# A change to a kernel

A Trainium2 kernel in Tile. Each change is traced through the code before it is run; then its result is given, and at the end why.

## The inputs

The reference program's inputs, by name, type and shape:

~~~text
L0_attn_x: float32 [16, 512, 128]
L0_attn_W_DKV: float32 [128, 32]
L0_attn_W_UK: float32 [32, 128]
L0_attn_W_UV: float32 [32, 128]
L0_attn_W_UQ: float32 [128, 128]
L0_attn_W_O: float32 [128, 128]
L0_ffn_wqkv: float32 [2, 128, 1536]
L0_ffn_q_scale: float32 [2, 64]
L0_ffn_k_scale: float32 [2, 64]
L0_ffn_wo: float32 [2, 512, 128]
L0_ffn_ln_g: float32 [2, 128]
L0_ffn_ln_b: float32 [2, 128]
L0_ffn_w1: float32 [2, 128, 682]
L0_ffn_b1: float32 [2, 682]
L0_ffn_w2: float32 [2, 341, 128]
L0_ffn_b2: float32 [2, 128]
L0_c: float32 [16, 128]
L0_wmod: float32 [128, 768]
~~~

## The kernel

This version passes the check below. Parts that the changes do not touch are left out, as marked.

~~~python
from contextlib import ExitStack
import concourse.bass as bass
import concourse.tile as tile
from concourse import bass_utils, mybir
from concourse.masks import make_identity
from concourse._compat import with_exitstack
F32 = mybir.dt.float32
I32 = mybir.dt.int32
F32R = mybir.dt.float32r
BF = mybir.dt.bfloat16
AF = mybir.ActivationFunctionType
ALU = mybir.AluOpType
AX = mybir.AxisListType
PSUM = bass.MemoryType.PSUM
DRAM = bass.MemoryType.DRAM
NEG = -1.0e30
EPS = 1.0e-5
PT0, PT1, PT2 = (3, 3, 2)
TB, TF, TV = (-3.3, (1.02, 1.4, 2.1), 0.84)
TO = (2.3, 1.75)
TA = (-8.0, -7.4, -7.0, -6.6, -6.0, -5.8, -5.4)
TX, TG, TS = (-12.0, -6.0, (-4.5, -3.3))
TD = (6.6, 7.7, 7.9, 8.5, 9.5, 9.9, 10.3, 11.1)
# ... lines 24 to 33 stand in the diff
MTL = (-8.0, -6.5)
UA, UC, UM = (8.3, 8.033, 6.3)
GA, GM, GL = (0.037, 2.139, 0.75)
FB = (2, 2, 2, 2, 3, 6, 5, 4)
BK = (3, 2, 2)
EC = (0, 0, 0, 0, 0, 0, 0, 0, 0, 0, 0, 0, 0)
class Plan:
    def __init__(self):
        self.steps = []
    def due(self, t, steps, dt=0.0):
        for i, f in enumerate(steps):
            self.steps.append((t + i * dt, len(self.steps), f))
    def run(self):
        for _, _, f in sorted(self.steps, key=lambda x: x[:2]):
            f()
def lazy(make, n):
    made = []
    def step(i):
        def f():
            if not made:
                made.append(make())
                assert len(made[0]) == n
            made[0][i]()
        return f
    return [step(i) for i in range(n)]
@with_exitstack
def kernel_body(
    ctx: ExitStack,
    tc: tile.TileContext,
# ... lines 63 to 82 left out
):
    nc = tc.nc
    B, T, D = x.shape
# ... lines 86 to 92 left out
    NB = T // 128
    ASC = 1.0 / (HD ** 0.5)
    QKS = 8.0
    const = ctx.enter_context(tc.tile_pool(name="const", bufs=1))
# ... lines 97 to 114 left out
                f()
            return later["e"][:, i, :]
        return bank(tag, BK[2])
    def copy(i, dst, src):
        (nc.scalar.copy, nc.vector.tensor_copy, nc.gpsimd.tensor_copy)[EC[i]](dst, src)
    def ps_s():
        return bank("s", BK[0])
    EXP_SET = "natural_log_exp_and_others"
    table = {"exp": None, "gelu": None}
    def act(kind, *a, **k):
        other = table["gelu" if kind == "exp" else "exp"]
        if kind == "exp" and table["set"] != "exp":
            pre = nc.scalar.preload_act_table_set(EXP_SET)
            if other is not None:
                after(pre, other)
            table["pre"] = pre
        table["set"] = kind
        ins = nc.scalar.activation(*a, **k)
        if kind == "exp":
            after(ins, table["pre"])
        elif other is not None:
            after(ins, other)
        table[kind] = ins
        return ins
    def after(ins, first):
        tc.add_manual_dep(
            ins.ins,
            first.ins.name,
            mybir.DependencyInfo(mybir.DependencyClass.NoSync, mybir.DependencyReason.DATA),
# ... lines 144 to 149 stand in the diff
        def s0():
            act("exp", t, v, AF.Ln)
            act("exp", y, t, AF.Exp, scale=-0.5)
        def s1():
            eng.tensor_tensor(t, y, y, ALU.mult)
        def s2():
            eng.scalar_tensor_tensor(t, t, -0.5, v, ALU.mult, ALU.mult)
        def s3():
            eng.scalar_tensor_tensor(y, t, 1.5, y, ALU.add, ALU.mult)
        def s2p():
            eng.tensor_tensor(t, t, v, ALU.mult)
            eng.tensor_scalar(t, t, -0.5, 1.5, ALU.mult, ALU.add)
        def s3p():
            eng.tensor_tensor(y, y, t, ALU.mult)
        return y, [s0, s1] + ([s2p, s3p] if eng is nc.gpsimd else [s2, s3])
    ident = const.tile([128, 128], F32, name="ident")
    make_identity(nc, ident)
    identb = const.tile([128, 128], BF, name="identb")
    nc.vector.tensor_copy(identb, ident)
    idm = const.tile([128, 2, 128], BF, name="idm")
    maskd = const.tile([128, 2, 128], BF, name="maskd")
    nc.gpsimd.memset(idm, 0.0)
    nc.gpsimd.memset(maskd, 0.0)
    for half in range(2):
        for a in range(2):
            v = idm[64 * half : 64 * half + 64, a, :]
            nc.gpsimd.affine_select(
                v, v, pattern=[[-1, 128]], compare_op=ALU.not_equal, fill=1.0, base=64 * a, channel_multiplier=1
            )
            v = maskd[64 * half : 64 * half + 64, a, :]
# ... lines 180 to 183 left out
    for first in (False, True):
        m = const.tile([128, 128], BF, name=f"maskl{int(first)}")
        nc.gpsimd.memset(m, 0.0)
        for half in range(2):
            mh = m[64 * half : 64 * half + 64]
            nc.gpsimd.affine_select(
                mh, mh, pattern=[[1, 128]], compare_op=ALU.is_ge, fill=-NEG, base=0, channel_multiplier=-1
            )
            nc.gpsimd.affine_select(
                mh, mh, pattern=[[-1, 128]], compare_op=ALU.is_ge, fill=-NEG, base=64, channel_multiplier=1
            )
        if first:
# ... lines 196 to 199 left out
    ys = const.tile([128, B, T + 1], F32, name="ys")
    nc.vector.memset(ys[64:128, :, 0:1], 0.0)
    mod = const.tile([128, 5, B], F32, name="mod")
    x1d = dram.tile([B * NB, 128, D], F32, name="x1d")
    wts = ctx.enter_context(tc.tile_pool(name="wts", bufs=1))
    weights = [{} for _ in range(DEPTH)]
    def load(other=False, **k):
        if other:
            return nc.scalar.dma_start(**k)
        return tc.keep_in_program_order(nc.sync.dma_start(**k))
    def split(src, shape, name):
        hi = wts.tile(shape, F32R, tag=name + "h", name=name + "h")
        lo = wts.tile(shape, F32R, tag=name + "l", name=name + "l")
        tc.keep_in_program_order(nc.scalar.copy(hi, src))
        tc.keep_in_program_order(nc.gpsimd.tensor_tensor(lo, src, hi.bitcast(F32), ALU.subtract))
        return hi, lo
    def stage(shape):
        t = wts.tile([128, 3 * INNER], F32, tag="stage", name="stage")
# ... lines 218 to 222 left out
    def weights_attn(l):
# ... lines 224 to 241 left out
        def g3():
            k_ = st_["qk"][:, 1, :]
            tc.keep_in_program_order(nc.gpsimd.tensor_scalar(k_, k_, -QKS, None, ALU.mult))
            tab = W["tab"] = wts.tile([128, NB, 4, LD], F32, tag="tab", name="tab")
            for j in range(4):
                tc.keep_in_program_order(
# ... lines 248 to 300 left out
    tl = tl_stack.enter_context(tc.tile_pool(name="tl", bufs=1))
    at = at_stack.enter_context(tc.tile_pool(name="at", bufs=1, side="right"))
# ... lines 303 to 306 left out
    gad = dram.tile([B, D], F32, name="gad")
# ... lines 308 to 313 left out
    c_sb = pp.tile([B, D], F32, name="c_sb")
# ... lines 315 to 326 left out
    scT = pp.tile([128, B], F32, name="scT")
    def prep_silu():
        e = pp.tile([B, D], F32, name="e")
# ... lines 330 to 334 left out
        nc.tensor.transpose(p[:, :B], e, ident[:B, :B])
        nc.vector.tensor_copy(scT, p[:, :B])
    def prep_mod(j0, j1):
        p = bank("m", BK[2])
        for j in range(j0, j1):
            ch = (1, 0, 4, 3, 5)[j]
            nc.tensor.matmul(
                p[:, j * B : (j + 1) * B], lhsT=wm[:, ch * D : (ch + 1) * D], rhs=scT, start=True, stop=True
            )
        nc.vector.tensor_copy(
            mod[:, j0:j1], p[:, j0 * B : j1 * B].rearrange("p (j b) -> p j b", j=j1 - j0)
# ... lines 346 to 353 left out
    def prep_k():
        p = bank("m", BK[2])
        nc.tensor.transpose(p[:NL, :128], wd, ident)
# ... lines 357 to 370 left out
    def prep_gates():
        gt = pp.tile([128, B], F32, name="gt")
        gs = pp.tile([128, B], F32, name="gs")
# ... lines 374 to 376 left out
        nc.tensor.matmul(p[:B, :D], lhsT=scT, rhs=wm[:, 2 * D : 3 * D], start=True, stop=True)
        ga = pp.tile([B, D], F32, name="ga")
        g0 = pp.tile([B, D], F32, name="g0")
        g1 = pp.tile([B, D], F32, name="g1")
        nc.vector.tensor_copy(g0, p[:B, :D])
# ... lines 382 to 405 left out
    def lnorm(src, dst, pool=False):
# ... lines 407 to 409 left out
        for n in range(NB):
            i_ = nc.vector.bn_stats(s6[:, n, :], src[:, n, :])
            if n == 0:
                tc.keep_in_program_order(i_)
# ... lines 414 to 416 left out
        rs, nwt = rsqrt_steps(tl, ve, [128, NB], "rs", nc.vector)
        for f in nwt:
            f()
        if pool:
            nc.gpsimd.tensor_tensor(dst, src, mv[:, :, 0:1].to_broadcast([128, NB, D]), ALU.subtract)
            nc.gpsimd.tensor_tensor(dst, dst, rs.unsqueeze(2).to_broadcast([128, NB, D]), ALU.mult)
            return
        for n in range(NB):
            nc.vector.tensor_scalar(
                dst[:, n, :], src[:, n, :], mv[:, n, 0:1], rs[:, n : n + 1], ALU.subtract, ALU.mult
            )
    def stage_a(b):
# ... lines 429 to 432 left out
        def a2():
            p = bank("m", BK[2])
            for n in range(NB):
                nc.tensor.transpose(p[:, n * 128 : (n + 1) * 128], s["xn"][:, n, :], ident)
# ... lines 437 to 440 left out
            def f():
                p = bank("m", BK[2])
                nc.tensor.matmul(p, lhsT=w, rhs=s["h"], start=True, stop=True)
                sp = at.tile([128, 3, T], BF, tag=key, bufs=2, name=key)
                rest = nc.vector if b == 0 else nc.gpsimd
                r = at.tile([128, T], F32, tag="spl", bufs=2, name="spl")
                copy(0, sp[:, 0, :], p)
                nc.vector.tensor_tensor(r, p, sp[:, 0, :], ALU.subtract)
                copy(1, sp[:, 1, :], r)
                rest.tensor_tensor(sp[:, 2, :], r, sp[:, 1, :], ALU.subtract)
                s[key] = sp
            return f
        def put(key):
            def f():
                sp = s[key]
                d = dram.tile([6, HD, NH, T], BF, tag=key + "d", bufs=3, name=key + "d")
                for o, n, part in ((0, 3, 0), (3, 2, 1), (5, 1, 2)):
                    src = sp[:, 0:n] if key == "kd" else sp[:, part : part + 1].to_broadcast([128, n, T])
                    load(b == 0 and key == "kd", out=d[o : o + n].rearrange("s d h t -> (d h) s t"), in_=src)
                s[key] = d
            return f
# ... lines 462 to 476 left out
        return [a1, a2, proj(wqp, "qd"), proj(wkp, "kd"), vproj, put("qd"), put("kd")]
    def load_stack(i):
        b, half = divmod(i, 2)
        for par in range(2):
            rows = slice(64 * par, 64 * par + R0)
            hs = slice(8 * par + 4 * half, 8 * par + 4 * half + 4)
# ... lines 483 to 515 left out
            def f():
                if hp == 0:
                    s["mx", g] = at.tile([128, NB, 4], F32, tag="mx", bufs=2, name="mx")
                p = two_banks()
                for par in range(2):
                    mm(p, 0, hp, par, 3)
                mmax(s["mx", g][:, 3, hp::2], p)
            return f
        def b20(hp):
            def f():
                p = two_banks()
                for par in range(2):
                    mm(p, 0, hp, par, 2)
                for par in range(2):
                    mm(p, 384, hp, par, 0)
                mx = s["mx", g]
                mmax(mx[:, 2, hp::2], p[:, :, 0:384])
                mmax(mx[:, 0, hp::2], p[:, :, 384:512])
# ... lines 534 to 570 left out
    def stage_c(u):
# ... lines 572 to 591 left out
            def f():
                pt = at.tile([128, 2, 512], F32, tag="pt0", bufs=PT0, name="pt0")
                p = two_banks()
                for par in range(2):
                    mm(p, 0, 0, hp, par)
                    pts[2 * par + hp, 0] = pt[:, par, :]
                act("exp", pt, p, AF.Exp, scale=ASC)
                zero(pt[:, :, 0:128], 2)
            return f
        def c1(hp):
            def f():
                pt = at.tile([128, 2, 512], F32, tag="pt1", bufs=PT1, name="pt1")
                p = two_banks()
                for kb, off in ((1, 0), (3, 384)):
                    for par in range(2):
                        mm(p, off, kb, hp, par)
                for par in range(2):
                    pts[2 * par + hp, 1] = pt[:, par, :]
                act("exp", pt, p, AF.Exp, scale=ASC)
                for off in (0, 384):
                    zero(pt[:, :, off : off + 128], 2)
# ... lines 613 to 622 left out
        def avk(kb):
            def f():
                if kb == 0:
                    pts["p"] = bank("m", BK[2])
                p = pts["p"]
                seg, off, n = SEG[kb]
                for hl in range(4):
                    h = 8 * (hl // 2) + 2 * g + hl % 2
                    mm_ = nc.tensor.matmul(
                        p[32 * hl : 32 * hl + 32, kb * 128 : T],
                        lhsT=va[:, kb, h * 9 : h * 9 + 32],
                        rhs=pts[hl, seg][:, off : off + n],
                        start=(kb == 0),
                        stop=(kb == 2),
                        skip_group_check=True,
                    )
                    if hl == 0:
                        tc.keep_in_program_order(mm_)
                if kb == 2:
                    if g % 2 == 0:
                        s["o"] = tl.tile([128, 2, T], F32, tag="o", bufs=2, name="o")
                    copy(3, s["o"][:, g % 2, :], p)
            return f
        def put():
            if g == 0:
                s["od"] = dram.tile([NH, HD + 1, T], F32, tag="od", bufs=2, name="od")
            if g % 2 == 0:
                return
            od = s["od"].rearrange("(r k j h) e t -> r k h e j t", r=2, k=2, j=2)
            for hl in range(4):
                load(out=od[hl // 2, g // 2, hl % 2], in_=s["o"][32 * hl : 32 * hl + HD + 1])
        return [c0(0), c0(1), c1(0), c1(1), c2] + [avk(kb) for kb in (0, 1, 3, 2)] + [put]
    def stage_d(b):
# ... lines 656 to 661 left out
        def d1r():
            tc.keep_in_program_order(nc.vector.reciprocal(s["rd"], s["rd"]))
# ... lines 664 to 672 left out
        def d2():
            tc.keep_in_program_order(nc.gpsimd.tensor_tensor(s["ctx"], s["ctx"], s["rb"], ALU.mult))
            s["cT"] = s["ctx"]
        def d3():
            p = bank("m", BK[2])
            for n in range(NB):
                i_ = nc.tensor.matmul(
                    p[:, n * 128 : (n + 1) * 128],
                    lhsT=s["cT"][:, n * 128 : (n + 1) * 128],
                    rhs=s["wog"],
                    start=True,
                    stop=True,
                )
                if n == 0:
                    tc.keep_in_program_order(i_)
            xf = s["x"].rearrange("p n d -> p (n d)")
            nc.vector.tensor_tensor(xf, p, xf, ALU.add)
            s["xn2"] = tl.tile([128, NB, D], F32, tag="xn", bufs=2, name="xn2")
            lnorm(s["x"], s["xn2"], True)
        def d3w():
            load(out=x1d[b * NB : (b + 1) * NB].rearrange("n p d -> p n d"), in_=s["x"])
        def d4():
            p = bank("m", BK[2])
            for n in range(NB):
                nc.tensor.transpose(p[:, n * 128 : (n + 1) * 128], s["xn2"][:, n, :], ident)
            nc.scalar.activation(
                ys[0:64, b, 0:T], p[0:64], AF.Identity, scale=mod[0:64, 2, b : b + 1], bias=mod[0:64, 3, b : b + 1]
            )
            nc.scalar.activation(
                ys[64:128, b, 1 : T + 1],
                p[64:128],
                AF.Identity,
                scale=mod[64:128, 2, b : b + 1],
                bias=mod[64:128, 3, b : b + 1],
            )
            del st[b]
# ... lines 709 to 717 stand in the diff
    FOUR = {"qT": ("wk", 2), "kT": ("wk", 2), "v1": ("wk", 2), "oh": ("wo", 1), "ol": ("wo", 1)}
    def flat(tag):
        return pool["wk"].tile([128, T], F32, tag=tag, bufs=FLAT[tag], name=tag)
    def four(tag):
        where, bufs = FOUR[tag]
        return pool[where].tile([128, 4, T], F32, tag=tag, bufs=bufs, name=tag)
    def small(tag, shape, bufs):
        return pool["wk"].tile(shape, F32, tag=tag, bufs=bufs, name=tag)
    def open_wk():
        at_stack.close()
        pair_stack.close()
        later["ps"] = ctx.enter_context(tc.tile_pool(name="pl", bufs=1, space=PSUM))
        later["e"] = later["ps"].tile([128, 2, 512], F32, name="ps_e")
        pool["wk"] = ctx.enter_context(tc.tile_pool(name="wk", bufs=1, side="right"))
    def open_wo():
        tl_stack.close()
        pool["wo"] = ctx.enter_context(tc.tile_pool(name="wo", bufs=1))
        pool["v2"] = []
        for i in range(2):
            v_ = pool["wo"].tile([128, NB, INNER], F32, name=f"v2_{i}")
            nc.gpsimd.memset(v_[0:64, 0, :], 0.0)
            pool["v2"].append(v_)
    def proj_steps(l, b):
        W = weights[l]
        s = sl[l, b] = {}
        y = ys[:, b, 0:T]
        def p0():
            hh = flat("hh").bitcast(F32R)
            hl = flat("hl").bitcast(F32R)
            copy(4, hh, y)
            nc.gpsimd.tensor_tensor(hl, y, hh.bitcast(F32), ALU.subtract)
            s["h"] = hh, hl
            s["q"] = four("qT")
            s["k"] = four("kT")
            s["v1"] = four("v1")
        def pair(n0):
            loc = {}
            def mm(n, j):
                cols = slice(n * 128, (n + 1) * 128)
                def f():
                    hh, hl = s["h"]
# ... lines 759 to 767 stand in the diff
                    if "ss" not in loc:
                        loc["ss"] = small("ss", [128, 2, 2, LH], 2)
                    pv = p.rearrange("p (h d) -> p h d", d=LD)
                    sq = flat("sq").rearrange("p (h d) -> p h d", d=LD)
                    nc.scalar.activation(sq, pv, AF.Square)
                    t1 = flat("t1").rearrange("p (h d) -> p h d", d=LD)
                    t2 = flat("t2").rearrange("p (h d) -> p h d", d=LD)
                    for k, t in enumerate((t1, t2)):
                        nc.vector.tensor_tensor(
                            t,
                            pv,
                            W["tab"][:, n, 2 * j + k, :].unsqueeze(1).to_broadcast([128, LH, LD]),
                            ALU.mult,
                        )
                    nc.vector.tensor_reduce(loc["ss"][:, n - n0, j, :], sq, AX.X, ALU.add)
                    r = flat("r").rearrange("p (h d) -> p h d", d=LD)
                    nc.gpsimd.tensor_tensor(
                        r.rearrange("p h (x d) -> p h x d", x=2),
                        t1.rearrange("p h (x d) -> p h x d", x=2),
                        t2.rearrange("p h (x d) -> p h x d", x=2)[:, :, ::-1, :],
                        ALU.add,
                    )
                    loc["r", n, j] = r
                return f
            def norm():
                ss = loc["ss"]
                nc.gpsimd.tensor_scalar(ss, ss, 1.0e-24, None, ALU.max)
                rk, nwt = rsqrt_steps(pool["wk"], ss, [128, 2, 2, LH], "rk", nc.gpsimd, 5)
                for f in nwt:
                    f()
                for n in (n0, n0 + 1):
                    s["rq", n] = rk[:, n - n0, 0, :]
                loc["rk"] = rk
            def kn(n):
                def f():
                    r = loc["r", n, 1]
                    nc.gpsimd.tensor_tensor(
                        r, r, loc["rk"][:, n - n0, 1, :].unsqueeze(2).to_broadcast([128, LH, LD]), ALU.mult
                    )
                return f
            def tr(n, j):
                def f():
# ... lines 810 to 816 stand in the diff
                        6 + j,
                        s["qk"[j]][:, :, n * 128 : (n + 1) * 128],
                        p.rearrange("p (c t) -> p c t", c=4),
                    )
                return f
            steps = []
            for n in (n0, n0 + 1):
                steps += [mm(n, 0), mm(n, 1), mm(n, 2), tr(n, 0)]
            return steps + [norm, kn(n0), kn(n0 + 1), tr(n0, 1), tr(n0 + 1, 1)]
        def shift_v():
            nc.sync.dma_start(out=pool["v2"][b % 2][64:128], in_=s["v1"][0:64])
            nc.sync.dma_start(out=pool["v2"][b % 2][0:64, 1:NB], in_=s["v1"][64:128, 0 : NB - 1])
        steps = [p0]
        for n in range(0, NB, 2):
            steps += pair(n)
        return steps + [shift_v]
    def chunk_steps(l, b, cc):
        s = sl[l, b]
        loc = {}
        q0 = 128 * cc
        mk = masks[int(cc == 0)]
        def s0(half):
            def f():
                pending[l, b, cc, half] = s1(half)
                for hp in (2 * half + 1, 2 * half):
                    for w in range(2):
                        k0 = q0 + 64 * w - 64
                        parts = [(0, k0, 128)] if k0 >= 0 else [(0, 0, 64), (64, 0, 64)]
# ... lines 845 to 851 stand in the diff
                                    start=True,
                                    stop=True,
                                    skip_group_check=True,
                                )
            return f
        def s1(half):
            def f():
                if pending.pop((l, b, cc, half), None) is None:
                    return
                m = small("m", [128, 4], 6)
                den = small("den", [128, 4], 6)
                pr = flat("pr").rearrange("p (h k) -> p h k", h=4)
                for i in range(4):
                    hp, par = 2 * half + i // 2, i % 2
                    nc.vector.tensor_tensor_reduce(
                        pr[:, i, :],
                        later["e"][:, par, hp * 128 : (hp + 1) * 128],
                        mk,
                        s["rq", cc][:, 2 * hp + par : 2 * hp + par + 1],
                        3.0e38,
                        ALU.add,
                        ALU.min,
                        m[:, i : i + 1],
                    )
                for i in range(4):
                    act(
                        "exp",
                        pr[:, i, :],
                        pr[:, i, :],
                        AF.Exp,
                        scale=-1.0,
                        bias=m[:, i : i + 1],
                        accum_out=den[:, i : i + 1],
                    )
                loc[half] = pr, den
            return f
        def nrm(half):
            def f():
                pr, den = loc[half]
                nc.vector.reciprocal(den, den)
                nc.gpsimd.tensor_tensor(pr, pr, den.unsqueeze(2).to_broadcast([128, 4, 128]), ALU.mult)
            return f
        def s2(half):
# ... lines 895 to 901 stand in the diff
            return f
        def s3(half):
            def f():
                if half == 0:
                    if cc == 0:
                        s["oh"] = four("oh").bitcast(F32R)
                        s["ol"] = four("ol").bitcast(F32R)
                    loc["p"] = third("m")
                p = loc["p"]
                for i in range(2):
                    hp = 2 * half + i
                    for w in range(2):
# ... lines 914 to 920 stand in the diff
                                start=True,
                                stop=True,
                                skip_group_check=True,
                            )
                if half == 1:
                    pv = p.rearrange("p (c t) -> p c t", c=4)
                    oh = s["oh"][:, :, q0 : q0 + 128]
                    copy(10, oh, pv)
                    nc.vector.tensor_tensor(s["ol"][:, :, q0 : q0 + 128], pv, oh.bitcast(F32), ALU.subtract)
            return f
        return [s0(0), s1(0), s0(1), s1(1), nrm(0), nrm(1), s2(0), s2(1), s3(0), s3(1)]
    def out_steps(l, b):
        s = sl[l, b]
        loc = {}
        def f(hp):
            def g():
                if hp == 0:
                    loc["p"] = third("m")
                p = loc["p"]
                woh, wol = weights[l]["o"]
                mm3(p, woh[:, hp, :], wol[:, hp, :], s["oh"][:, hp, :], s["ol"][:, hp, :], hp == 0, hp == 3)
                if hp == 3:
                    for r0, o in ((0, 0), (64, 1)):
                        v = ys[r0 : r0 + 64, b, o : o + T]
                        nc.vector.tensor_tensor(v, p[r0 : r0 + 64], v, ALU.add)
                    del sl[l, b]
            return g
        return [f(hp) for hp in range(4)]
    z_ = {}
    rsd = [dram.tile([B, T], F32, name=f"rsd{l}") for l in range(DEPTH)]
    mvs = {}
# ... lines 952 to 958 stand in the diff
    def variance(l, b, p):
        if b % 2 == 0:
# ... lines 961 to 967 stand in the diff
        for n in range(NB):
            nc.vector.bn_aggr(mv[:, n, :], s6[:, n, :])
    def stat_steps(l, b):
        def f1():
            variance(l, b, third("m"))
        def f2():
            if b % 2 == 0:
                return
            ve = small("lve", [128, 2, NB], 2)
            nc.gpsimd.tensor_scalar(ve, mvs.pop((l, b - 1))[:, :, :, 1], EPS, None, ALU.add)
            rs, nwt = rsqrt_steps(pool["wk"], ve, [128, 2, NB], "ls", nc.gpsimd, 2)
            for f in nwt:
                f()
            roots[l, b - 1] = rs
        def f3():
            if b % 2 == 1:
                put_roots(l, b - 1, third("m"))
        return [f1, f2, f3]
    def mlp_steps(l, b):
        last = l == DEPTH - 1
        W = weights[l]
        s = {}
        def f0():
            if b < EARLY or b % 2 == 1:
                return
            for i in range(2):
                variance(l, b + i, third("e"))
            ve = small("lve", [128, 2, NB], 2)
            nt = small("mnt", [128, 2, NB], 1)
            rs = small("mrs", [128, 2, NB], 1)
            nc.vector.tensor_scalar(ve, mvs.pop((l, b))[:, :, :, 1], EPS, None, ALU.add)
            nc.vector.tensor_scalar(nt.bitcast(I32), ve.bitcast(I32), 1, None, ALU.logical_shift_right)
            nc.vector.tensor_scalar(
                rs.bitcast(I32), nt.bitcast(I32), -1, 0x5F3759DF, ALU.mult, ALU.add
            )
            for _ in range(3):
                nc.gpsimd.tensor_tensor(nt, rs, rs, ALU.mult)
                nc.gpsimd.tensor_tensor(nt, nt, ve, ALU.mult)
                nc.gpsimd.tensor_scalar(nt, nt, -0.5, 1.5, ALU.mult, ALU.add)
                nc.gpsimd.tensor_tensor(rs, rs, nt, ALU.mult)
            roots[l, b] = rs
# ... lines 1009 to 1011 left out
        def f1():
            s["rs"] = flat("hh")
            nc.sync.dma_start(out=s["rs"], in_=rsd[l][b].unsqueeze(0).to_broadcast([128, T]))
        def f2():
            z = flat("r")
            nc.vector.tensor_tensor(z, ys[:, b, 0:T], s["rs"], ALU.mult)
# ... lines 1018 to 1023 left out
            def f():
                zh, zl = s["zT"]
                p = ps_s()
                mm3(p, W["1"][0][:, 3 + i, :], W["1"][1][:, 3 + i, :], zh, zl, True, True)
                g = flat("pT")
                act("gelu", g, p, AF.Gelu, bias=W["b"][:, 3 + i : 4 + i])
                s["g", i] = g
            return f
        def up(i):
            def f():
                zh, zl = s["zT"]
                p = ps_s() if b < 2 else third("e")
                mm3(p, W["1"][0][:, i, :], W["1"][1][:, i, :], zh, zl, True, True)
                u = flat("pr")
                nc.vector.scalar_tensor_tensor(u, p, W["b"][:, i : i + 1], s["g", i], ALU.add, ALU.mult)
                if i == 0:
                    s["u"] = four("qT").bitcast(F32R), four("kT").bitcast(F32R)
                uh, ul = (t[:, i, :] for t in s["u"])
                copy(12, uh, u)
                nc.gpsimd.tensor_tensor(ul, u, uh.bitcast(F32), ALU.subtract)
            return f
        def down(i):
            def f():
                if i == 0:
                    s["p"] = bank("m", BK[2])
                p = s["p"]
                uh, ul = (t[:, i, :] for t in s["u"])
                mm3(p, W["2"][0][:, i, :], W["2"][1][:, i, :], uh, ul, i == 0, i == 2)
                if i < 2:
                    return
                if last:
                    s["x1"] = four("v1")[:, 0, :]
                    nc.sync.dma_start(
                        out=s["x1"].rearrange("p (n d) -> p n d", n=NB),
                        in_=x1d[b * NB : (b + 1) * NB].rearrange("n p d -> p n d"),
                    )
                for r0, o in ((0, 0), (64, 1)):
                    v = ys[r0 : r0 + 64, b, o : o + T]
                    nc.vector.scalar_tensor_tensor(
                        v, p[r0 : r0 + 64], W["b"][r0 : r0 + 64, 6:7], v, ALU.add, ALU.add
                    )
            return f
        def f5():
            gy = flat("hl")
            for r0, o in ((0, 0), (64, 1)):
                nc.scalar.activation(
                    gy[r0 : r0 + 64],
                    ys[r0 : r0 + 64, b, o : o + T],
                    AF.Copy,
                    scale=mod[r0 : r0 + 64, 4, b : b + 1],
# ... lines 1074 to 1080 stand in the diff
                out=out[b].rearrange("(n p) d -> p n d", p=128), in_=ot.rearrange("p (n d) -> p n d", n=NB)
            )
        steps = [f0, f0p, f1, f2]
        for i in range(3):
            steps += [gate(i), up(i)]
        steps += [down(i) for i in range(3)]
        return steps + ([f5] if last else [])
    load_x(0)
    nc.sync.dma_start(out=c_sb, in_=c)
    prep_loads()
    minus = pp.tile([2, T], BF, name="minus")
    nc.gpsimd.memset(minus, -1.0)
    if B > 1:
        load_x(1)
    for i in range(NS):
        new_stack(i)
    NU = 4 * B
    head = stage_a(0)
    head[0]()
    prep_silu()
    prep_mod(0, 2)
    prep_q()
    prep_k()
    for f in head[1:4]:
        f()
    head[5]()
    head[6]()
    prep_mod(2, 5)
    prep_gates()
# ... lines 1110 to 1114 left out
    head[4]()
    plan = Plan()
    due = plan.due
    for u in range(NU):
        bs = lazy(lambda u=u: stage_b(u), 8)
        due(UA * (u + TB), bs[:5], 0.2 * UA)
        for t, f in zip(TF, bs[5:]):
            due(UA * (u + TB + t), [f])
        cs = lazy(lambda u=u: stage_c(u), 10)
        due(UA * (u + 0.04), cs[:5], UA / 5)
        due(UA * (u + TV), cs[5:9], UA * 0.25)
        due(UA * (u + TO[u >= NU - 2]), cs[9:])
    for b in range(B):
        if b >= 1:
            for t, f in zip(TA, lazy(lambda b=b: stage_a(b), 7)):
                due(UA * (4 * b + t), [f])
            for i, t in enumerate(TS):
                due(UA * (4 * b + t), [lambda i=i, b=b: load_stack(2 * b + i)])
        if b % 2 == 0:
            due(UA * (4 * b + max(TG, -4.0 * b)), [lambda b=b: load_gates(b // 2)])
        if b >= 2:
            due(UA * (4 * b + TX), [lambda b=b: load_x(b)])
        for t, f in zip({B - 2: TDM, B - 1: TDL}.get(b, TD), lazy(lambda b=b: stage_d(b), 8)):
            due(UA * (4 * b + t), [f])
    due(UA * min(12, NU), weights_attn(0), 1.5 * UA)
    done = UA * (NU + TV + 1.0)
    due(done, [open_wk])
    due(UA * (4 * B - 4 + TDL[-1]) + 0.01, [open_wo])
    start = done + 0.1 + GA
# ... lines 1144 to 1170 stand in the diff
                due(t1 + UM * (b + t), [f])
        if not last:
            due(freed, weights_attn(l + 1), UM)
        start = max(t1 + UM * B + GL, freed + 0.1)
    plan.run()
_INS = [
    "L0_attn_x", "L0_attn_W_DKV", "L0_attn_W_UK", "L0_attn_W_UV", "L0_attn_W_UQ", "L0_attn_W_O",
    "L0_ffn_wqkv", "L0_ffn_q_scale", "L0_ffn_k_scale", "L0_ffn_wo", "L0_ffn_ln_g", "L0_ffn_ln_b",
    "L0_ffn_w1", "L0_ffn_b1", "L0_ffn_w2", "L0_ffn_b2", "L0_c", "L0_wmod",
]
def rope_table():
    import numpy as np
    f = np.float32
    half = np.arange(0, 64, 2).astype(f)
    inv = (f(1.0) / np.power(f(10000.0), half / f(64.0))).astype(f)
    t = np.arange(512).astype(f)
    fr = (t[:, None] * inv[None, :]).astype(f)
    base = ((half + f(25.6)) / f(89.6)).astype(f)
    power = ((t - f(256.0)) / f(32.0)).astype(f)
    sc = np.power(base[None, :], power[:, None]).astype(f)
    cos, sin = np.cos(fr), np.sin(fr)
    rows = []
    for s in (sc, f(1.0) / sc):
        rows.append(np.concatenate([cos * s, cos * s], axis=1))
        rows.append(np.concatenate([sin * s, -(sin * s)], axis=1))
    tab = np.stack(rows, axis=1).astype(f)
    return np.ascontiguousarray(tab.reshape(4, 128, 4, 64))
def kernel(**inputs):
# ... lines 1199 to 1216 left out
~~~

## The check

Each version is built for the chip and then run in the instruction-level simulator with its race detector on. The run must end, and the outputs must be finite and agree with the reference within bounds. A version can fail by a data race, a semaphore race, a deadlock, NaN or inf, wrong values, a read of memory that it has not written, or a refusal by the build. The simulator fills memory that was never written with NaN and refuses most reads of bytes that still belong to an earlier tile. Tile gives a tile its slot at its first write; tiles of one tag take their slots in the order in which the code first writes them, while other ready work may be reordered; a deadlock over slots is found when the kernel is built.

## Change 1, to the kernel above

~~~diff
--- before.py
+++ after.py
@@ -24,10 +24,11 @@
 TDM = (6.6, 7.7, 7.9, 8.5, 10.3, 10.7, 11.1, 12.0)
 TDL = (5.2, 6.3, 6.4, 6.9, 7.7, 8.1, 8.5, 9.0)
 LP, LV = (0.019, 1.192)
-LQ = (0.0, 0.33, 0.26, 1.705)
-LN = (0.563, 0.62, 1.5, 1.9, 2.9)
-LC = (-0.1, 0.149, 0.4, 0.637, 0.789, 1.2, 1.14, 1.7, 2.1, 2.531)
-LW, LWD = (2.8, 0.169)
+LQ = (0.0, 0.01, 0.02, 1.6)
+LN = (0.563, 0.62, 1.3, 1.62, 2.62)
+LC = (-0.58, -0.5, -0.57, -0.48, 0.2, 0.5, 1.3, 1.31, 1.75, 1.76)
+LW = (3.03, 3.04, 3.55, 3.56)
+T0, T1 = (0.0, -1.0)
 LP0, LP1 = (-3.063, 0.706)
 MT = (-3.0, -1.044, -0.081, 0.079, 0.264, 0.82, 0.69, 1.583, 0.71, 0.968, 1.97, 2.863)
 EARLY, LS = 14, (0.3, 0.9, 2.0)
@@ -144,6 +145,19 @@
             reason="table set",
         )
     table["set"] = None
+    strict = {"on": False}
+    def matmul(*a, **k):
+        ins = nc.tensor.matmul(*a, **k)
+        return tc.keep_in_program_order(ins) if strict["on"] else ins
+    def transpose(*a):
+        ins = nc.tensor.transpose(*a)
+        return tc.keep_in_program_order(ins) if strict["on"] else ins
+    def in_order(f):
+        def g():
+            strict["on"] = True
+            f()
+            strict["on"] = False
+        return g
     def rsqrt_steps(pool, v, shape, tag, eng, bufs=2):
         y = pool.tile(shape, F32, tag=tag + "y", bufs=bufs, name=tag + "y")
         t = pool.tile(shape, F32, tag=tag + "t", bufs=2, name=tag + "t")
@@ -709,9 +723,9 @@
         return [d1, d1r, d1w, d1b, d2, d3, d3w, d4]
     HC = [(o, min(128, HID - o)) for o in range(0, HID, 128)]
     def mm3(p, wh, wl, mh, ml, start, stop):
-        nc.tensor.matmul(p, lhsT=wh, rhs=mh, start=start, stop=False)
-        nc.tensor.matmul(p, lhsT=wh, rhs=ml, start=False, stop=False)
-        nc.tensor.matmul(p, lhsT=wl, rhs=mh, start=False, stop=stop)
+        matmul(p, lhsT=wh, rhs=mh, start=start, stop=False)
+        matmul(p, lhsT=wh, rhs=ml, start=False, stop=False)
+        matmul(p, lhsT=wl, rhs=mh, start=False, stop=stop)
     pool = {}
     sl = {}
     FLAT = dict(zip(("hh", "hl", "sq", "t1", "t2", "r", "pr", "pT"), FB))
@@ -759,9 +773,9 @@
                     wqh, wql = W["qkv"]
                     p = ps_s()
                     wc = slice(j * INNER, (j + 1) * INNER)
-                    nc.tensor.matmul(p, lhsT=hh[:, cols], rhs=wqh[:, wc], start=True, stop=False)
-                    nc.tensor.matmul(p, lhsT=hh[:, cols], rhs=wql[:, wc], start=False, stop=False)
-                    nc.tensor.matmul(p, lhsT=hl[:, cols], rhs=wqh[:, wc], start=False, stop=True)
+                    matmul(p, lhsT=hh[:, cols], rhs=wqh[:, wc], start=True, stop=False)
+                    matmul(p, lhsT=hh[:, cols], rhs=wql[:, wc], start=False, stop=False)
+                    matmul(p, lhsT=hl[:, cols], rhs=wqh[:, wc], start=False, stop=True)
                     if j == 2:
                         copy(5, s["v1"][:, n, :], p)
                         return
@@ -810,7 +824,7 @@
                     p = third("m")
                     r = loc.pop(("r", n, j)).rearrange("p h d -> p (h d)")
                     for hp in range(4):
-                        nc.tensor.transpose(
+                        transpose(
                             p[:, hp * 128 : (hp + 1) * 128], r[:, hp * 128 : (hp + 1) * 128], ident
                         )
                     copy(
@@ -845,7 +859,7 @@
                         for par in range(2):
                             r0 = 64 * par
                             for o, kk, n in parts:
-                                nc.tensor.matmul(
+                                matmul(
                                     later["e"][64 * w : 64 * w + 64, par, hp * 128 + o : hp * 128 + o + n],
                                     lhsT=s["q"][r0 : r0 + 64, hp, q0 + 64 * w : q0 + 64 * w + 64],
                                     rhs=s["k"][r0 : r0 + 64, hp, kk : kk + n],
@@ -895,7 +909,7 @@
             def f():
                 p = third("m")
                 for i in range(4):
-                    nc.tensor.transpose(p[:, i * 128 : (i + 1) * 128], loc[half][0][:, i, :], ident)
+                    transpose(p[:, i * 128 : (i + 1) * 128], loc[half][0][:, i, :], ident)
                 pT = flat("pT").rearrange("p (h q) -> p h q", h=4)
                 copy(8 + half, pT.rearrange("p h q -> p (h q)"), p)
                 loc["pT", half] = pT
@@ -914,7 +928,7 @@
                         v = pool["v2"][b % 2] if w == 0 else s["v1"]
                         for par in range(2):
                             h = 2 * hp + par
-                            nc.tensor.matmul(
+                            matmul(
                                 p[64 * par : 64 * par + 64, hp * 128 + 64 * w : hp * 128 + 64 * w + 64],
                                 lhsT=v[:, cc, h * LD : (h + 1) * LD],
                                 rhs=loc["pT", half][:, 2 * i + par, 64 * w : 64 * w + 64],
@@ -952,7 +966,7 @@
     roots = {}
     def put_roots(l, b, p):
         rs = roots.pop((l, b))
-        nc.tensor.transpose(p[: 2 * NB, 0:128], rs.rearrange("p i n -> p (i n)"), ident)
+        transpose(p[: 2 * NB, 0:128], rs.rearrange("p i n -> p (i n)"), ident)
         t = small("rst", [2 * NB, 128], 1)
         nc.vector.tensor_copy(t, p[: 2 * NB, 0:128])
         nc.sync.dma_start(out=rsd[l][b : b + 2].rearrange("b (n t) -> (b n) t", n=NB), in_=t)
@@ -961,7 +975,7 @@
             mvs[l, b] = small("lmv", [128, 2, NB, 2], 2)
         mv = mvs[l, b - b % 2][:, b % 2]
         for n in range(NB):
-            nc.tensor.transpose(p[:, n * 128 : (n + 1) * 128], ys[:, b, n * 128 : (n + 1) * 128], ident)
+            transpose(p[:, n * 128 : (n + 1) * 128], ys[:, b, n * 128 : (n + 1) * 128], ident)
         s6 = small("ms6", [128, NB, 6], 2)
         for n in range(NB):
             nc.vector.bn_stats(s6[:, n, :], p[:, n * 128 : (n + 1) * 128])
@@ -1074,7 +1088,7 @@
                 )
             p = bank("m", BK[2])
             for n in range(NB):
-                nc.tensor.transpose(p[:, n * 128 : (n + 1) * 128], gy[:, n * 128 : (n + 1) * 128], ident)
+                transpose(p[:, n * 128 : (n + 1) * 128], gy[:, n * 128 : (n + 1) * 128], ident)
             ot = flat("sq")
             nc.vector.tensor_tensor(ot, p, s["x1"], ALU.add)
             nc.sync.dma_start(
@@ -1144,27 +1158,30 @@
     for l in range(DEPTH):
         last = l == DEPTH - 1
         t0 = start - LP0 * UC
+        def put(t, f):
+            due(t0 + UC * t, [in_order(f) if T0 <= t < 4 * B + T1 else f])
         for b in range(B):
             steps = lazy(lambda l=l, b=b: proj_steps(l, b), 2 + 13 * (NB // 2))
             first, step = (LP0, LP1) if b == 0 else (4 * (b - 1) + LP, 1.0)
-            due(t0 + UC * (first - (0.0 if b == 0 else 0.5)), steps[:1])
+            put(first - (0.0 if b == 0 else 0.5), steps[0])
             for j in range(NB // 2):
                 ps = steps[1 + 13 * j : 14 + 13 * j]
                 for i in range(2):
                     for t, f in zip(LQ, ps[4 * i : 4 * i + 4]):
-                        due(t0 + UC * (first + step * (2 * j + i) + t), [f])
+                        put(first + step * (2 * j + i) + t, f)
                 for t, f in zip(LN, ps[8:]):
-                    due(t0 + UC * (first + step * (2 * j + 1) + t), [f])
-            due(t0 + UC * (first + step * 3 + LV), steps[-1:])
+                    put(first + step * (2 * j + 1) + t, f)
+            put(first + step * 3 + LV, steps[-1])
             for cc in range(NB):
                 for t, f in zip(LC, lazy(lambda l=l, b=b, cc=cc: chunk_steps(l, b, cc), 10)):
-                    due(t0 + UC * (4 * b + cc + t), [f])
-            due(t0 + UC * (4 * b + 3 + LW), lazy(lambda l=l, b=b: out_steps(l, b), 4), LWD * UC)
+                    put(4 * b + cc + t, f)
+            for t, f in zip(LW, lazy(lambda l=l, b=b: out_steps(l, b), 4)):
+                put(4 * b + 3 + t, f)
             if b < EARLY:
                 for t, f in zip(LS, lazy(lambda l=l, b=b: stat_steps(l, b), 3)):
-                    due(t0 + UC * (4 * b + 3 + LW + 4 * LWD + t), [f])
+                    put(4 * b + 3 + LW[-1] + t, f)
         due(t0 + 8 * UC, weights_mlp(l), 2 * UC)
-        freed = t0 + UC * (4 * (B - 1) + 3 + LW + 4 * LWD)
+        freed = t0 + UC * (4 * (B - 1) + 3 + LW[-1] + 0.17)
         t1 = max(t0 + 4 * B * UC + GM, freed - UM * (B - 2 + MTL[0]) + 0.1)
         for b in range(B):
             for t, f in zip(MTL + MT, lazy(lambda l=l, b=b: mlp_steps(l, b), 13 + int(last))):
~~~

### Trace

1. Hunks in diff order.
 - Constants: `LQ`, `LN`, `LC` move the projection and chunk steps. `LW` becomes four explicit times and `LWD` goes. `T0, T1 = (0.0, -1.0)` is new.
 - New `strict`, `matmul`, `transpose`, `in_order`: a kept program order on TensorE while the flag is on.
 - `mm3`, the projection matmuls (tag "s"), `tr` (`third("m")`), `s0` (banks of `later["e"]`), `s2` and `s3` (`third("m")`), `put_roots`, `variance` and `f5` call the wrappers. Operands are unchanged.
 - Scheduling loop: `put(t, f)` wraps a step when `0 <= t < 4*B - 1`. Out steps go to 4b+3+LW, stat steps to 4b+3+3.56+LS, and `freed` uses `LW[-1] + 0.17`.

2. Wrappers. `in_order` sets the flag, runs `f()`, then clears it. `lazy` may build the list inside, but building issues nothing on TensorE. `ins` goes to `tc.keep_in_program_order`, the form that `avk` already uses. The inner `put` in the last loop does not disturb `stage_a` or `stage_c`, whose own `put` is local to each. No operand changes, so there is no legality question here.

3. Does `s0` read q and k after they are produced? For b>=1, first = 4(b-1)+0.019. In units after 4(b-1), q block 0 is written at 1.619, k block 0 at 1.019+1.62=2.639, k block 1 at 3.639, k block 2 at 4.639 and k block 3 at 5.639. The `s0(0)` steps run at 3.42, 4.42, 5.42 and 6.42, each after its newest block. For b=0 (first -3.063, step 0.706), k blocks land at -0.737, 0.263, 0.675 and 1.675, against `s0(0)` at -0.58, 0.42, 1.42 and 2.42. `s["rq", cc]` comes from `norm` at -1.794 and -0.382 for b=0, before `s1` at -0.5 and 1.5. The reads are in order.

4. Does the new order `s0(0)`, `s0(1)`, `s1(0)`, `s1(1)` damage `later["e"]`? Half 0 uses columns 0 to 255 of each bank and half 1 uses 256 to 511. `start=True` in half 1 clears accumulate bits of the bank, not data, by the Trainium skill's PSUM page, and every group is a single matmul. Row tile `64*par` goes to bank `par`, so two row tiles do not share a bank. The next chunk's `s0(0)` at +0.42 comes after `s1(1)` at -0.48. Closed.

5. Tag "r", 6 slots. In the steady state, live tiles peak at 5 (for example at 3.03: r(1,1), r(2,0), r(2,1), r(3,0), r(3,1)). For b=0 the eighth tile, r(3,1), is issued at -0.935. At that point r(0,1), r(1,0), r(1,1), r(2,0), r(2,1) and r(3,0) are live, and only r(0,0) was released, at -1.463. Does that lock? The release comes from `tr(1,0)` at -0.757, whose t is below `T0`, so it is not kept, and it does not depend on r(3,1). The GpSimd write simply waits. No cycle.

6. Tag "v1", 2 slots. `mm(0,2)` of b+1 runs at 4b+0.039, while v1 of b-1 is read until `s3(1)` of its chunk 3 at 4b+0.76. The blocked instruction is `copy(5, s["v1"][:, n, :], p)`, not a TensorE one. It holds one of three "s" banks, and the next "s" users come at 4b+1.019, after the release. No cycle.

7. Tags "pr" and "pT". pr lives from -0.5 to 1.31 per chunk, two per chunk, so at most 4 of 5 slots. pT lives from 1.3 to 1.76, so 2 of 4. qT of b+2 is first written at 4(b+1)+1.619, after the last read of b at 4b+2.43. These fit.

8. Tag "oh" and tag "ol": `"oh": ("wo", 1), "ol": ("wo", 1)`, one slot each. First write of `s["oh"]` for b is `copy(10, oh, pv)` in `s3(1)` of cc=0, at 4b+1.76. Last reads are `mm3(p, woh[:, hp, :], ..., s["oh"][:, hp, :], ...)` at 4b+6.03, 6.04, 6.55 and 6.56. For b+1 the first write is at 4(b+1)+1.76 = 4b+5.76, which is before 4b+6.56. With the old numbers it was 4b+6.531 against a last out step at 4b+3+2.8+0.507 = 4b+6.307, so the single slot sufficed.
 With b=0: oh(1) is wanted at 5.76 while oh(0) is released only after 6.56.

9. Does that wait alone lock? The blocked instructions are the copy and the subtraction, neither on TensorE. The out matmuls at 6.03 could still go. The cost is that the bank `loc["p"]` of b=1, cc=0, filled at 5.75 and 5.76, stays held until oh(0) is released.

10. Tag "m" has `BK[2]` = 2 banks. Walk for b=0:
 - 5.75, 5.76: `s3` of (b=1, cc=0) takes bank A; its drain waits for oh(0).
 - 6.03: `out_steps` hp 0, `loc["p"] = third("m")`, takes bank B.
 - 6.04: hp 1, same bank.
 - 6.30: `s2(0)` of (b=1, cc=1), at 4+1+1.3, does `p = third("m")` and transposes into it. A third "m" tile is needed.
 - 6.55, 6.56: hp 2 and hp 3 into bank B; only then are bank B and oh(0) released.
 No free bank exists at 6.30: A waits for hp 3 and B waits for hp 3.

11. Can hp 2 and hp 3 pass the transposes of `s2(0)`? Their times 6.30, 6.55 and 6.56 lie in `0 <= t < 4*B - 1` as soon as B is at least 2, and `EARLY` = 14 points to a larger B. All are then issued with `strict["on"]` true, through `transpose(p[:, i * 128 ...` and through `mm3`'s `matmul`. They are kept in program order, so hp 2 stays behind the blocked transpose. In the old code `mm3` and `s2` were plain `nc.tensor` calls, free to be reordered.

12. Could `third("m")` give another bank? Its head is left out. The visible ends are `return later["e"][:, i, :]` and `return bank(tag, BK[2])`, and callers ask for "e" by name when they want that tile, so "m" takes the two-bank path. The printed lines leave no third "m" slot.

13. Remaining places. Stat steps at 4b+6.86, 7.46 and 8.56 follow the out step at 6.56, and `mvs` and `roots` are filled before use. `freed` at +0.17 after the last out step follows the last read of the weights. No other fault stands out.

14. Weighing. The cycle is: transpose of `s2(0)` waits for an "m" bank; bank A waits for `copy(10, ...)`; that waits for the one "oh" slot; the slot waits for out hp 2 and 3; these are kept behind the transpose. Every edge is fixed by program order or slot count, so it holds on every schedule and is met when slots are given at build. The reads in step 3 and the bank use in step 4 are sound. The forecast is a deadlock over slots; the remaining doubt is the hidden part of `third`.

Verdict before the run: it deadlocks (chance of passing: 6 in 100).

### Result

The version deadlocked.

~~~text
DeadlockException: Deadlock detected!
Tile bb_21983 (needed by I-21984, InstMemset from kernel.py::278) is waiting for a slot of tag 'bb' (without tag= or offset=, a tile's tag is its name) of pool 'wts' (bufs=1); all of that tag's slots are held by bb_12077.
Tile stage_12667 (needed by I-12668, InstMemset from kernel.py::307) is waiting for a slot of tag 'stage' (without tag= or offset=, a tile's tag is its name) of pool 'wts' (bufs=1); all of that tag's slots are held by stage_12086.
Tile hh_13167 (needed by I-13169, InstTensorCopy from kernel.py::120) is waiting for a slot of tag 'hh' (without tag= or offset=, a tile's tag is its name) of pool 'wk' (bufs=2); all of that tag's slots are held by hh_12015, hh_12608.
Tile oh_12325 (needed by I-12344, InstTensorCopy from kernel.py::120) is waiting for a slot of tag 'oh' (without tag= or offset=, a tile's tag is its name) of pool 'wo' (bufs=1); all of that tag's slots are held by oh_11760.
Tile ps_x_12413 (needed by I-12414, InstMatmult from kernel.py::153) is waiting for a slot of tag 'x' of pool 'pl' (bufs=1); all of that tag's slots are held by ps_x_12327.
If the tiles on a line above must be live at the same time, raise bufs= for their tag or give some of them another tag.
  line 1230, in kernel: with _tile.TileContext(nc, schedule_with_timeline_sim=True) as tc:
~~~

## Trying a fix

Steps 8 and 11 found it: `oh_12325` waits for `oh_11760`, bufs=1, so `ps_x_12327` stays held and transpose I-12414 blocks the out matmuls; tag "x" is likely a third bank. `LW` can end between 1.76 and 2.76; moving it costs no SBUF, unlike extra "oh" and "ol" slots.

~~~diff
--- before.py
+++ after.py
@@ -28,5 +28,5 @@
 LN = (0.563, 0.62, 1.3, 1.62, 2.62)
 LC = (-0.58, -0.5, -0.57, -0.48, 0.2, 0.5, 1.3, 1.31, 1.75, 1.76)
-LW = (3.03, 3.04, 3.55, 3.56)
+LW = (2.03, 2.04, 2.55, 2.56)
 T0, T1 = (0.0, -1.0)
 LP0, LP1 = (-3.063, 0.706)
~~~

The out steps now stand at 4b+5.03 to 4b+5.56, after the last `s3(1)` at 4b+4.76 and before the next batch's write of "oh" and "ol" at 4b+5.76. Their bank is open across only the two `s2` steps, so three banks suffice. The stat steps and `freed` move one unit earlier, still after their producers. The risk is the left-out `third`, and a later slot cycle near the MLP that this deadlock hid. Chance of passing: 83 in 100.

The patched version passed the check.

The run confirms that ending the out steps before the next batch's first "oh" write removes the deadlock; it was not run on a chip. The patch cures the fault and keeps every wrapper. It gives up the out steps' later place: hp 0 now stands 0.27 units after `s3(1)`, before 1.27. A second slot for "oh" and "ol" is another place, untried. That "three banks suffice" rests on the left-out `third`, and no run tested it alone.

## Why change 1 failed

The deciding rule is in the code: a tag with one slot, whose last reads come in code order after the next batch's first write, locks once kept TensorE order puts ahead of those reads an instruction that waits for a bank whose release itself waits for that write. The message supplies the holders. Before the change the last read preceded that write, and these TensorE calls were not kept in order.

On a chip. The build stops while the instructions are being ordered, so no program exists and nothing reaches a chip.

The trace in hindsight. The forecast was right. Steps 8 and 11 decided it.

Step 10 is false: "No free bank exists at 6.30: A waits for hp 3 and B waits for hp 3". The message shows the blocked TensorE instruction waiting on tag 'x' of pool 'pl', so `third("m")` has a further bank. With it, the block likely falls on `s2(1)`, 0.01 units later.

Step 12 is false: "The printed lines leave no third "m" slot", and so is its ""m" takes the two-bank path". It rested on a left-out head, as it admitted. Step 14 repeats it: "transpose of `s2(0)` waits for an "m" bank"; the tag is 'x'.

The result settles the doubt about `third`: one more bank does not break the cycle. The patched version leaves `third` as it is and passes.

To carry over. When a retiming also fixes the order on one engine, compare the last read of each tile with the first write of the tile that takes its slot; for a single-slot tag that is the next tile of that tag, for "oh" here the next batch's. If the write comes first, check whether a kept instruction that waits, directly or through a held bank, for that write stands ahead of the releasing reads.
